# A change to a kernel

A Trainium2 kernel in raw Bass. Each change is traced through the code before it is run; then its result is given, and at the end why.

## The inputs

From the reference program:

~~~python
kernel_name = 'mk_perceiver_d2_seqx_r8_3d9806'
~~~

The reference program's inputs, by name, type and shape:

~~~text
x: float32 [32, 32, 128]
ctx_1024: float32 [32, 257, 128]
L0_attn_Wk: float32 [128, 128]
L0_attn_Wv: float32 [128, 128]
L0_attn_Wr: float32 [128, 128]
L0_attn_Wo: float32 [128, 128]
L0_attn_time_decay: float32 [128]
L0_attn_time_first: float32 [128]
L0_attn_time_mix_key: float32 [128]
L0_attn_time_mix_value: float32 [128]
L0_attn_time_mix_receptance: float32 [128]
L0_ffn_shared_up: float32 [512, 128]
L0_ffn_shared_gate: float32 [512, 128]
L0_ffn_shared_down: float32 [128, 512]
L0_ffn_routed_up: float32 [7, 512, 128]
L0_ffn_routed_gate: float32 [7, 512, 128]
L0_ffn_routed_down: float32 [7, 128, 512]
L0_ffn_router_w: float32 [7, 128]
L1_xattn_w1: float32 [128, 512]
L1_xattn_b1: float32 [512]
L1_xattn_w2: float32 [512, 128]
L1_xattn_b2: float32 [128]
L1_xattn_g1: float32 [128]
L1_xattn_beta1: float32 [128]
L1_xattn_g2: float32 [128]
L1_xattn_beta2: float32 [128]
L1_xattn_g3: float32 [128]
L1_xattn_beta3: float32 [128]
L1_attn_Wq: float32 [128, 128]
L1_attn_bq: float32 [128]
L1_attn_Wk: float32 [128, 128]
L1_attn_bk: float32 [128]
L1_attn_Wv: float32 [128, 128]
L1_attn_bv: float32 [128]
L1_attn_Wo: float32 [128, 128]
L1_attn_bo: float32 [128]
L1_attn_Whel: float32 [16, 64, 8]
L1_attn_bhel: float32 [16, 64]
L1_ffn_gate: float32 [128, 16]
L1_ffn_W1: float32 [16, 128, 256]
L1_ffn_b1: float32 [16, 256]
L1_ffn_W2: float32 [16, 256, 128]
L1_ffn_b2: float32 [16, 128]
~~~

## The kernel

This version passes the check below. Parts that the changes do not touch are left out, as marked.

~~~python
import math
from contextlib import ExitStack
import concourse.bass as bass
from concourse import mybir
F32 = mybir.dt.float32
F32R = mybir.dt.float32r
BF16 = mybir.dt.bfloat16
I32 = mybir.dt.int32
ALU = mybir.AluOpType
ACT = mybir.ActivationFunctionType
AX = mybir.AxisListType
P = 128
NSEQ, T, D = 32, 32, 128
NT = NSEQ * T // P
HT = NT // 2
# ... lines 16 to 18 left out
S = 257
EPS = 1e-5
# ... lines 21 to 30 left out
MATS = [("Wk", D), ("Wv", D), ("Wr", D), ("Wo", D), ("router", NE0 - 1), ("dw1", FFD), ("dw2", FFD),
        ("WqE", D), ("WkE", D), ("WvT", D), ("WoT", D), ("Whel", NH // 2 * 2 * P), ("WqD", 4 * P), ("WkD", 4 * P),
        ("gate", NE1)]
ROWS = [("g1", D), ("be1", D), ("g2", D), ("be2", D), ("g3", D), ("be3", D), ("b2", D), ("bv", D), ("bo", D)]
CONSTS = [("ident", P), ("causal", P), ("seq4", SPT), ("slot4", SPT * HD), ("biaslo", 1), ("maskA", 1), ("maskB", 1),
# ... lines 36 to 46 left out
def build(nc, d):
    with ExitStack() as ctx:
        def sb(name, shape, dt=F32):
            return ctx.enter_context(nc.sbuf_tensor(name, shape, dt))
        def sem(name):
            return ctx.enter_context(nc.semaphore(name))
        turn = [ctx.enter_context(nc.psum_tensor(f"turn{k}", [P, 512], F32)) for k in range(2)]
        pair = [ctx.enter_context(nc.psum_tensor(f"pair{k}", [P, 2, 512], F32)) for k in range(3)]
        bank = [turn[k][:, :] for k in range(2)] + [pair[k][:, j, :] for k in range(3) for j in range(2)]
# ... lines 56 to 64 left out
        X = sb("X", [P, NT, D])
        Y = sb("Y", [P, NT, D])
        Y2b = sb("Y2b", [P, NT * D + 8])
        Y2 = Y2b[:, 0:NT * D].rearrange("p (t h) -> p t h", t=NT)
        YT = sb("YT", [P, NT * P])
        st = sb("st", [P, NT, 6])
        mv = sb("mv", [P, NT, 2])
        ve, ry, rt = sb("ve", [P, NT]), sb("ry", [P, NT]), sb("rt", [P, NT])
# ... lines 73 to 100 left out
        def slot(k, n=1):
            return work[:, k * HN:(k + n) * HN]
        def vcol(name, k=0, n=1):
            return vec[:, VEC_AT[name][0] + k:VEC_AT[name][0] + k + n]
        def mcol(name, k=0, n=None):
            a, w = MAT_AT[name]
            return mat[:, a + k:a + k + (w if n is None else n)]
        def rcol(name):
            return row[:, ROW_AT[name][0]:ROW_AT[name][0] + D]
        def ccol(name):
            return con[:, CON_AT[name][0]:CON_AT[name][0] + CON_AT[name][1]]
        def half(buf, h):
            return buf[:, h * HT:(h + 1) * HT, :].rearrange("p t h -> p (t h)")
# ... lines 114 to 117 left out
        ident = ccol("ident")
        cprobs = lambda t: work[:, t * 260:t * 260 + S]
        cpT = lambda t: work[:, 2200 + t * 256:2200 + (t + 1) * 256]
        rmix = lambda h, g: slot(3 * h + g)
        rexp = lambda h, k: slot(6 + 4 * h + k)
        mo, tdt = slot(15), slot(16)
# ... lines 124 to 128 left out
        act_out = [slot(1), slot(2)]
        moe_copy = lambda h: slot(5 + h)
        g3f = arena_r[0:3 * NE1, 18 * HN:20 * HN]
        mb2_parts = [arena_r[0:3 * NE1, 20 * HN + k * D:20 * HN + (k + 1) * D] for k in range(2)]
        sprob, spT, smask = (lambda h: slot(11 + h)), (lambda h: slot(13 + h)), (lambda h: slot(15 + h))
        hid = lambda h: slot(4 * h, 4)
# ... lines 135 to 146 left out
        sq = lambda m: slot(4 + 2 * (m % 2), 2)
        n2 = lambda m: slot(8 + m % 2)
        sx, ex, ets = (lambda u: slot(10 + u % 2)), (lambda u: slot(12 + u % 2)), (lambda u: slot(14 + u % 2))
        oT = lambda h: slot(16)
        hsum, hm = (lambda u: hstat[:, 16 * (u % 2):16 * (u % 2) + 16]), hstat[:, 32:48]
        vb_at = [Y2b[:, 0:HN], wraw[:, 0:HN], arena[:, 30 * HN:31 * HN], arena[:, 31 * HN:32 * HN],
                 Y2b[:, HN:2 * HN], wraw[:, HN:2 * HN], wraw[:, 2 * HN:3 * HN], slot(17)]
# ... lines 154 to 158 left out
        HEL_HI = 11
        def whel(b, par):
            buf, b = (wh[0], b) if b < HEL_HI else (wl[0], b - HEL_HI)
            at = b * P + T * (1 - par)
            return buf[:, at:at + P]
        first_pair = arena[:, 26 * HN:28 * HN]
        def parts_of(w):
            return gpart[:, 0:NT * 3 * w].rearrange("p (t n) -> p t n", t=NT)
        x_loaded, con_loaded, par_loaded, zl_loaded = sem("x_loaded"), sem("con_loaded"), sem("par_loaded"), sem("zl_loaded")
        zT_loaded, z_loaded = ([sem(f"{n}_loaded{t}") for t in range(NT)] for n in ("zT", "z"))
        rw_loaded = sem("rw_loaded")
        z_turned, z_copied = sem("z_turned"), sem("z_copied")
        TURN_AT = [(2, 3), (6, 7)]
        dve_step, act_step, pool_step = sem("dve_step"), sem("act_step"), sem("pool_step")
        const_ready = sem("const_ready")
        eps_ready, n_var, n_inv = sem("eps_ready"), sem("n_var"), sem("n_inv")
        tok_ready = sem("tok_ready")
        tr_done = sem("tr_done")
        feat_ready = sem("feat_ready")
        y_hi, y_lo, y_lo2 = sem("y_hi"), sem("y_lo"), sem("y_lo2")
        c_scores, c_max, c_probs, c_key, c_ptr, c_pT, c_out, c_x = (
            sem("c_" + n) for n in ("scores", "max", "probs", "key", "ptr", "pT", "out", "x"))
        r_decay = sem("r_decay")
        r_omt, r_w, r_kvr, r_er, r_arg, r_relu, r_exp, r_rw, r_out = (
            sem("r_" + n) for n in ("omt", "w", "kvr", "er", "arg", "relu", "exp", "rw", "out"))
        m_logits, m_shift, m_exp, m_parts, m_gT, m_g3, m_gf, m_b2 = (
            sem("m_" + n) for n in ("logits", "shift", "exp", "parts", "gT", "g3", "gf", "b2"))
        LOGITS, MIXED_OUT = [bank[0], bank[6]], [bank[2], bank[6]]
# ... lines 187 to 192 stand in the diff
        h_s, h_sxa, h_sxd, h_sub, h_exp, h_sum, h_et, h_ets, h_pv, h_o, h_out, h_x = (
            sem("h_" + n) for n in ("s", "sxa", "sxd", "sub", "exp", "sum", "et", "ets", "pv", "o", "out", "x"))
        moe = [{n: sem(f"moe{k}_{n}") for n in (
            "wload", "whi", "wsplit", "gbc", "xcm", "xch", "xcp", "gate", "mm", "act", "mul", "hi", "prod", "down",
            "copied", "back", "x")} for k in range(2)]
        stored = sem("stored")
        NF0, NF1 = FF0 // P, FF1 // P
        STEPS0 = [(k, h, f) for k in range(2) for h in range(2) for f in range(NF0)]
        STEPS1 = [(k, h, f) for k in range(4) for h in range(2) for f in range(NF1)]
        GBC0, GATE0, UP0 = bank[0], bank[2], [bank[3], bank[4], bank[5], bank[1]]
        UP1 = bank[2:6]
        BACK = [bank[0], bank[3]]
        LAST0, LAST1 = ((len(s) - n - 1, len(s) - 1) for s, n in ((STEPS0, NF0), (STEPS1, NF1)))
        FREE0 = {"mul": 2, "prod": 4, "down": 2, "xcm": 2, "mm": 2 * NF0, "act": 1}
        FREE1 = {"mul": 2 * NF1, "prod": 4, "down": 4, "act": 4}
        SUMMED = [[len(s) * (n - 1) + at + 1 + free["down"] for at in last]
                  for s, n, last, free in ((STEPS0, NE0 // 2, LAST0, FREE0), (STEPS1, NE1 // 4, LAST1, FREE1))]
        WC = FF0
        WCH0, WCH1 = W0C // WC, W1C // WC
        ph4 = [b[:, 0:HN] for b in ph] + [b[:, W1C:W1C + HN] for b in wh]
        pl4 = [b[:, 0:HN] for b in pl] + [b[:, W1C:W1C + HN] for b in wl]
        def bodies(eng, n, body, peeled=0):
            for i in range(peeled):
# ... lines 216 to 223 left out
        def _(sp):
            xv = d["x"].rearrange("(t p) h -> p t h", p=P)
            sp.dma_start(X[:, :, :], xv).then_inc(x_loaded, 16)
# ... lines 227 to 253 left out
            for s in range(4):
                j, k = s // 2, s % 2
                for g in range(4):
                    pr = 2 * g + k
                    hd = 2 * pr + j
                    to = slice(64 * j + T, 64 * j + 2 * T)
# ... lines 260 to 278 left out
            for h in range(2):
                sp.wait_ge(moe[1]["x"], h + 1)
                sp.dma_start(ov[:, h * HT:(h + 1) * HT, :], X[:, h * HT:(h + 1) * HT, :]).then_inc(stored, 16)
            sp.wait_ge(stored, 32)
        @block.tensor
        def _(pe):
            turns = [0]
            def turn4(src):
                n = turns[0]
                turns[0] += 1
                pe.wait_ge(tok_ready, n + 1)
                if n >= 2:
                    pe.wait_ge(feat_ready, n - 1)
                for i in range(HT):
                    last = pe.transpose(blk(bank[n % 2], i), src(i), ident)
# ... lines 294 to 299 left out
            def cross(call, between=None):
# ... lines 301 to 312 left out
                def turn_probs(t):
# ... lines 314 to 318 left out
                    for c in range(2):
                        last = pe.transpose(blk(b, c), blk(cprobs(t), c), ident)
# ... lines 321 to 347 left out
            def logits(name, ne, call, tiles):
                for t in tiles:
                    last = pe.matmul(LOGITS[call][:, t * NE1:t * NE1 + ne], blk(YT, t), mcol(name), start=True, stop=True)
# ... lines 351 to 358 left out
            def turn_back(m, h):
                pe.wait_ge(m["copied"], h + 1)
                for i in range(HT):
                    last = pe.transpose(blk(BACK[h], i), blk(moe_copy(h), i), ident)
# ... lines 363 to 367 left out
            def moe0():
# ... lines 369 to 376 left out
                def gate(i, q):
                    k, h, f = STEPS0[q % len(STEPS0)]
                    pe.wait_ge(m["act"], len(STEPS0) * i + q + FREE0["act"])
                    a, cols = slice(f * P, (f + 1) * P), slice(h * HN, (h + 1) * HN)
                    mm3(GATE0, wh[k][:, a], wl[k][:, a], yTh[:, cols], yTl[:, cols], True, True)\
                        .then_inc(m["gate"], 1)
                def value(q, xh, xl):
                    k, h, f = STEPS0[q % len(STEPS0)]
                    b = slice(FF0 + f * P, FF0 + (f + 1) * P)
                    mm3(UP0[q % 4], wh[k][:, b], wl[k][:, b], xh, xl, True, True).then_inc(m["mm"], 1)
                def shared_value(q):
                    cols = slice(STEPS0[q][1] * HN, (STEPS0[q][1] + 1) * HN)
# ... lines 389 to 404 left out
                def down(i, q, whole):
# ... lines 406 to 408 left out
                    c = slice(2 * FF0 + f * P, 2 * FF0 + (f + 1) * P)
# ... lines 410 to 421 left out
                def first_values():
                    pe.sem_inc(m["mm"], FREE0["mm"])
                    pe.sem_inc(m["down"], FREE0["down"])
# ... lines 425 to 441 left out
            def moe1():
                m = moe[1]
                pe.sem_inc(m["down"], FREE1["down"])
# ... lines 445 to 451 left out
                def up(i, q):
                    k, h, f = STEPS1[q % len(STEPS1)]
                    base = len(STEPS1) * i
                    cols = slice(h * HN, (h + 1) * HN)
# ... lines 456 to 458 left out
                    a = slice((k % 2) * 2 * FF1 + f * P, (k % 2) * 2 * FF1 + (f + 1) * P)
                    mm3(UP1[q % 4], wh[1 - k // 2][:, a], wl[1 - k // 2][:, a], yTh[:, cols], yTl[:, cols], True, True)\
                        .then_inc(m["mm"], 1)
                def down(i, q, whole):
                    k, h, f = STEPS1[q]
                    pe.wait_ge(m["prod"], len(STEPS1) * i + q + 1 + FREE1["prod"])
                    c = slice((k % 2) * 2 * FF1 + FF1 + f * P, (k % 2) * 2 * FF1 + FF1 + (f + 1) * P)
# ... lines 466 to 495 left out
            def turn_rows(t):
                pe.wait_ge(zT_loaded[t], 16)
                for k in range(2):
                    for i in range(4):
                        b, c = SPT * t + 2 * k + i // 2, i % 2
                        last = pe.transpose(blk(bank[TURN_AT[t][k]], i), zT[:, b, c * P:(c + 1) * P], ident)
# ... lines 502 to 506 left out
            for h in range(2):
                n = turn4(lambda i: Y[:, h * HT + i, :])
# ... lines 509 to 517 left out
            n = turn4(lambda i: Y[:, i, :])
# ... lines 519 to 521 left out
            n = turn4(lambda i: Y[:, HT + i, :])
# ... lines 523 to 532 left out
            for h in range(2):
                if h == 1:
                    idle(7, 7)
                pe.wait_ge(r_rw, h + 1)
                for i in range(HT):
                    last = pe.matmul(blk(MIXED_OUT[h], i), blk(rw(h), i), mcol("Wo"), start=True, stop=True)
                last.then_inc(r_out, 1)
                if h == 1:
                    first_values()
                idle((19, 8)[h], 7)
                n = turn4(lambda i: Y[:, h * HT + i, :])
                idle(2, 7)
                pe.wait_ge(feat_ready, n)
                logits("router", NE0 - 1, 0, range(h * HT, (h + 1) * HT))
            first_gates()
            turn_gates(3 * NE0, 0)
            main()
            for h in range(2):
                idle((7, 5)[h], 5)
                n = turn4(lambda i: Y[:, h * HT + i, :])
                idle(2, 5)
                pe.wait_ge(feat_ready, n)
                for i in range(HT):
                    y = blk(yt(h), i)
# ... lines 557 to 562 stand in the diff
                pe.wait_ge(feat_ready, n)
                for i in range(HT):
                    last = pe.matmul(blk(bank[6 + h], i), blk(spT(h), i), Y[:, h * HT + i, :], start=True, stop=True)
                last.then_inc(a_out, 1)
            def turn_half(h):
                return turn4(lambda i: Y2[:, h * HT + i, :])
            def other_turns(t):
                if t == 2:
                    pe.wait_ge(feat_ready, turn_half(1))
                if t == NT:
                    idle(16, 2)
                    turn_half(0)
            idle(18, 5)
            n = turn_half(0)
            idle(2, 5)
            pe.wait_ge(feat_ready, n)
            cross(1, other_turns)
            for h in range(2):
                if h == 1:
                    turn_half(1)
                pe.wait_ge(feat_ready, 13 + h)
                for f in range(FFD // P):
                    u = h * (FFD // P) + f
# ... lines 586 to 589 left out
                    pe.matmul(bank[2 + u % 2], blk(mcol("dw1"), f), yt(h), start=True, stop=True).then_inc(f_h, 1)
                pe.wait_ge(f_relu, (h + 1) * (FFD // P))
                pe.wait_ge(c_pT, 2 * NT)
                for i in range(HT):
                    for f in range(FFD // P):
                        last = pe.matmul(blk(bank[4 + h], i), blk(hid(h), f * HT + i), blk(mcol("dw2"), f),
                                         start=f == 0, stop=f == FFD // P - 1)
                last.then_inc(f_out, 1)
            def dots(u, w):
                h, g = HEL[u]
                cols = slice(h * HN, (h + 1) * HN)
# ... lines 601 to 629 left out
            def score(u, p):
# ... lines 631 to 639 left out
                for i in range(2):
                    cols = slice((2 * p + i) * P, (2 * p + i + 1) * P)
                    for k in range(2):
                        for j in range(2):
                            o = pair[2][:, j, (2 * i + k) * P:(2 * i + k + 1) * P]
                            rows = slice(64 * j, 64 * j + 64)
                            pe.matmul(o, rot(4 * u + k)[rows, cols], rot(4 * u + 2 + k)[rows, cols],
                                      start=True, stop=False, skip_group_check=True)
                        for j in range(2):
                            o = pair[2][:, j, (2 * i + k) * P:(2 * i + k + 1) * P]
                            rows = slice(64 * j, 64 * j + 64)
# ... lines 651 to 653 left out
            def turn_weights(u):
# ... lines 655 to 660 left out
                for i in range(HT):
                    last = pe.transpose(blk(bank[0], i), blk(ex(u), i), ident)
# ... lines 663 to 675 left out
            def values(t, b):
                by_slot = mcol("WvT").rearrange("p (g s x) -> p s g x", g=4, s=4)
# ... lines 678 to 683 left out
            def turn_results(h):
                if h == 0:
                    pe.wait_ge(h_ets, 5)
                turn4(lambda i: Y[:, h * HT + i, :])
            def project_out(h):
# ... lines 689 to 691 left out
                for i in range(HT):
                    last = pe.matmul(blk(bank[1], i), blk(oT(h), i), mcol("WoT"), start=True, stop=True)
                last.then_inc(h_out, 1)
            n = turn4(lambda i: Y[:, i, :])
# ... lines 696 to 704 left out
            for u in range(len(HEL) + 2):
# ... lines 706 to 721 left out
                if u == 1:
                    pe.wait_ge(h_dk, 3)
                    turn4(lambda i: Y[:, HT + i, :])
# ... lines 725 to 735 left out
            for h in range(2):
# ... lines 737 to 739 left out
                n = turn4(lambda i: Y[:, h * HT + i, :])
# ... lines 741 to 745 left out
        def _(act):
            count = {"turn": 0, "step": 0, "norm": 0}
            def step(ins):
                count["step"] += 1
                ins.then_inc(act_step, 1)
                act.wait_ge(act_step, count["step"])
            def copy_turned(dst):
# ... lines 753 to 755 left out
                act.activation(dst, bank[n % 2], ACT.Copy).then_inc(feat_ready, 1)
            def inverse_std(*halves):
                hs = slice(halves[0] * HT, (halves[-1] + 1) * HT)
                count["norm"] += 1
                act.wait_ge(n_var, count["norm"])
                step(act.activation(ry[:, hs], mv[:, hs, 1], ACT.Ln, bias=eps[:, :]))
                act.activation(ry[:, hs], ry[:, hs], ACT.Exp, scale=-0.5).then_inc(n_inv, 1)
            def round_turned(h):
                act.wait_ge(feat_ready, count["turn"])
                c = slice(h * HN, (h + 1) * HN)
                act.activation(yTh[:, c], YT[:, c], ACT.Copy).then_inc(y_hi, 1)
            def weights_hi(m, load, k, c, free):
# ... lines 768 to 770 left out
                cols = slice(c * WC, (c + 1) * WC)
                act.activation(wh[k][:, cols], wraw[:, cols], ACT.Copy).then_inc(m["whi"], 1)
# ... lines 773 to 777 left out
            def copy_rows(t):
                for k in range(2):
                    act.wait_ge(z_turned, 2 * t + k + 1)
                    act.activation(rows_of(t, k), bank[TURN_AT[t][k]], ACT.Copy).then_inc(z_copied, 1)
# ... lines 782 to 795 left out
            for g, (w, mix) in enumerate((("Wk", "tmk"), ("Wv", "tmv"), ("Wr", "tmr"))):
                act.activation(mix_w(0, g), mcol(w), ACT.Copy, scale=vcol(mix)).then_inc(r_w, 1)
                act.activation(mix_w(1, g), mcol(w), ACT.Copy, scale=omt[:, g:g + 1]).then_inc(r_w, 1)
# ... lines 799 to 822 left out
            def copy_sum(m, h):
                act.wait_ge(m["down"], SUMMED[m is moe[1]][h])
                act.activation(moe_copy(h), bank[6 + h], ACT.Copy).then_inc(m["copied"], 1)
            def body0(i, last):
# ... lines 827 to 834 left out
                for q in range(len(STEPS0)):
# ... lines 836 to 841 left out
                    if f == 1 and not (last and un == 3) and not (peeled and un == 0):
                        act.wait_ge(m["xcm"], 4 * i + un + FREE0["xcm"])
                        act.wait_ge(m["mm"], NF0 * (4 * i + un) + FREE0["mm"])
                        act.activation(xch[(un + 1) % 2][:, :], GBC0, ACT.Copy).then_inc(m["xch"], 1)
                    c = q % (2 * NF0) - 2
                    if 0 <= c < WCH0 and not (last and k == 1):
                        weights_hi(m, 2 * i + k + 1, (k + 1) % 2, c, 2 * NF0 * (2 * i + k) + FREE0["down"])
                    act.wait_ge(m["mul"], base + q + 1 + FREE0["mul"])
                    act.wait_ge(m["down"], base + q + FREE0["down"] - 1)
                    if last and q == len(STEPS0) - 1:
                        act.preload_act_table_set(LN_EXP)
                    act.activation(ph[q % 2][:, :], UP0[q % 4], ACT.Copy).then_inc(m["hi"], 1)
                    if last and q == len(STEPS0) - NF0:
                        copy_sum(m, 0)
            m = moe[0]
            act.sem_inc(m["act"], FREE0["act"])
            act.preload_act_table(ACT.Silu)
            bodies(act, NE0 // 2, body0, 1)
            copy_sum(m, 1)
            for h in range(2):
                inverse_std(h)
                copy_turned(yt(h))
            for h in range(2):
                act.wait_ge(a_masked, h + 1)
                for i in range(HT):
                    t = h * HT + i
                    last = act.activation(blk(sprob(h), i), blk(smask(h), i), ACT.Exp, bias=nmx[:, t:t + 1],
                                          scale=scale, accum_out=ssum[:, t:t + 1])
# ... lines 870 to 875 stand in the diff
            inverse_std(1)
            for t in range(NT):
                act.wait_ge(c_max, t + 1)
                act.activation(cprobs(t), bank[2 + t % 2][:, 0:S], ACT.Exp, bias=nmx[:, t:t + 1], scale=scale,
                               accum_out=ssum[:, t:t + 1]).then_inc(c_probs, 1)
                if t == 2:
                    copy_turned(yt(1))
            inverse_std(0)
            for h in range(2):
                copy_turned(yt(h))
                act.wait_ge(c_key, 2 * NT)
                for f in range(FFD // P):
                    u = h * (FFD // P) + f
                    act.wait_ge(f_h, u + 1)
                    act.activation(hid(h)[:, f * HN:(f + 1) * HN], bank[2 + u % 2], ACT.Relu,
                                   bias=vcol("db1", f)).then_inc(f_relu, 1)
                    if f == 0:
                        inverse_std(1 - h)
            def squares(m):
                if m >= 2:
                    act.wait_ge(h_n2, m - 1)
                for j in range(2):
                    n = 2 * m + j
# ... lines 899 to 904 left out
            def extract(u, p):
# ... lines 906 to 908 left out
                for j in (2, 3):
                    rows = slice(T * j, T * j + T)
                    last = act.activation(own_scores(u, p, rows), own_banks(rows), ACT.Copy)
# ... lines 912 to 933 left out
            for u in range(len(HEL) + 2):
# ... lines 935 to 949 left out
                if u >= 2:
# ... lines 951 to 953 left out
                    act.activation(ets(u - 2), bank[0], ACT.Copy).then_inc(h_ets, 1)
# ... lines 955 to 971 left out
            act.sem_inc(m["act"], FREE1["act"])
# ... lines 973 to 987 left out
            def body1(i, last):
                m, base = moe[1], len(STEPS1) * i
                for q in range(len(STEPS1)):
                    act.wait_ge(m["mul"], base + q + 1 + FREE1["mul"])
                    act.wait_ge(m["down"], base + q - 3 + FREE1["down"])
                    act.activation(ph4[q % 4], UP1[q % 4], ACT.Copy).then_inc(m["hi"], 1)
# ... lines 994 to 997 left out
            for h in range(2):
                act.wait_ge(m_g3, 3 + h)
                c = slice(h * HN, (h + 1) * HN)
                act.activation(g3f[:, c], g3b[0:3 * NE1, c], ACT.Copy).then_inc(m_gf, 1)
# ... lines 1002 to 1005 left out
        def _(pool):
# ... lines 1007 to 1009 left out
            pool.memset(eps[:, :], EPS).then_inc(eps_ready, 1)
            pool.memset(ck[:, :], LN2 * 10)
            pool.memset(hc[:, :], 0.0)
            pool.memset(mcol("Whel"), 0.0).then_inc(h_zero, 1)
            pool.wait_ge(con_loaded, 16)
            pool.tensor_copy(identb[:, :], ident)
# ... lines 1016 to 1022 left out
            pool.tensor_tensor(omt[:, :], omt[:, :], vcol("tmk", 0, 3), ALU.subtract).then_inc(r_omt, 1)
            pool.wait_ge(par_loaded, 4 * 16)
            pool.sem_inc(const_ready, 1)
            def y_rest(h, n):
                pool.wait_ge(y_hi, n)
                c = slice(h * HN, (h + 1) * HN)
                pool.tensor_tensor(yTl[:, c], YT[:, c], yTh[:, c].bitcast(F32), ALU.subtract).then_inc(y_lo, 1)
            def weights_lo(m, nch, load, k):
                for c in range(nch):
                    cols = slice(c * WC, (c + 1) * WC)
                    pool.wait_ge(m["whi"], nch * load + c + 1)
                    pool.tensor_tensor(wl[k][:, cols], wraw[:, cols], wh[k][:, cols].bitcast(F32), ALU.subtract)\
# ... lines 1035 to 1043 left out
            pool.wait_ge(tok_ready, 8)
# ... lines 1045 to 1051 left out
            pool.tensor_scalar(hc[:, 0:8], hc[:, 0:8], m_bias, None, ALU.add).then_inc(pool_step, 1)
            pool.wait_ge(strips_loaded, 64 * 16)
            whole = HEL_HI * P + T
            parts = [(wh[0][:, 0:whole], mcol("Whel", 0, whole)), (wl[0][:, 0:5 * P], mcol("Whel", HEL_HI * P, 5 * P))]
            for w, raw in parts:
                pool.tensor_scalar(w, raw, m_third, None, ALU.mult).then_inc(pool_step, 1)
            pool.wait_ge(pool_step, 4)
            pool.tensor_scalar(hc[:, 8:16], hc[:, 0:8], m_second, None, ALU.mult)
            pool.tensor_scalar(hc[:, 24:28], hc[:, 4:8], m_even, None, ALU.mult)
            strips = [(xch[0][:, :], xcl[0][:, :], mcol("WqD")), (xch[1][:, :], xcl[1][:, :], mcol("WkD"))]
# ... lines 1062 to 1064 left out
            for w, raw in parts:
                pool.tensor_tensor(w, raw, w.bitcast(F32), ALU.subtract)
            for hi, lo, w in strips:
                last = pool.tensor_tensor(lo, w, hi.bitcast(F32), ALU.subtract)
            last.then_inc(h_w, 1)
            def stack_q(u):
                pool.wait_ge(h_dq, u + 1)
                s = two_rows(stack(u, 0))
                pool.tensor_tensor(s, by_parity(dot_q(u)), s.bitcast(F32), ALU.subtract).then_inc(h_qs, 1)
            def add_squares(m):
# ... lines 1075 to 1078 left out
                pool.tensor_tensor(n2(m).rearrange("p (j m) -> p j m", j=2), s4[:, :, 0], s4[:, :, 1], ALU.add)\
                    .then_inc(h_n2, 1)
            def pair_hi(src, k, c):
                cols = slice(c * WC, (c + 1) * WC)
                own_wait(pool)
                pool.tensor_copy(wh[1 - k][:, cols], src[:, cols]).then_inc(moe[1]["whi"], 1)
            def pair_lo(src, load, k, c):
                cols = slice(c * WC, (c + 1) * WC)
                pool.wait_ge(moe[1]["whi"], WCH1 * load + c + 1)
                pool.tensor_tensor(wl[1 - k][:, cols], src[:, cols], wh[1 - k][:, cols].bitcast(F32), ALU.subtract)\
# ... lines 1089 to 1092 left out
            pool.tensor_tensor(mb2_parts[1], mb2[:, :], mb2_parts[0].bitcast(F32), ALU.subtract).then_inc(m_b2, 1)
# ... lines 1094 to 1121 left out
        def _(dve):
            count = {"step": 0, "norm": 0}
            def step(ins):
                count["step"] += 1
                ins.then_inc(dve_step, 1)
                dve.wait_ge(dve_step, count["step"])
            def statistics(halves, src):
                ts = range(halves[0] * HT, (halves[-1] + 1) * HT)
                for t in ts:
                    last = dve.bn_stats(st[:, t, :], src[:, t, :])
                step(last)
                for t in ts:
                    last = dve.bn_aggr(mv[:, t, :], st[:, t, :])
                count["norm"] += 1
                last.then_inc(n_var, 1)
                return count["norm"]
            def layernorm(halves, src, dst, after=None):
                normal(halves, src, dst, statistics(halves, src), after)
            def normal(halves, src, dst, n, after=None):
                hs = slice(halves[0] * HT, (halves[-1] + 1) * HT)
                dve.wait_ge(n_var, n)
                v, r, w = ve[:, hs], ry[:, hs], rt[:, hs]
                step(dve.tensor_scalar(v, mv[:, hs, 1], EPS, None, ALU.add))
                dve.wait_ge(n_inv, n)
                step(dve.tensor_tensor(w, r, r, ALU.mult))
                step(dve.scalar_tensor_tensor(w, w, -0.5, v, ALU.mult, ALU.mult))
                step(dve.scalar_tensor_tensor(r, w, 1.5, r, ALU.add, ALU.mult))
                for h in halves:
                    for t in range(h * HT, (h + 1) * HT):
                        last = dve.tensor_scalar(dst[:, t, :], src[:, t, :], mv[:, t, 0:1], ry[:, t:t + 1],
                                                 ALU.subtract, ALU.mult)
                    if after is None:
                        last.then_inc(tok_ready, 1)
# ... lines 1155 to 1166 stand in the diff
                    step(dve.tensor_reduce(nmx[:, t:t + 1], bank[2 + t % 2][:, 0:S], AX.X, ALU.max))
                    dve.tensor_scalar(nmx[:, t:t + 1], nmx[:, t:t + 1], -float(D) ** -0.5, None, ALU.mult)\
                        .then_inc(c_max, 1)
                def last_key(t):
                    v, weight = (X, Y2)[call][:, t, :], cprobs(t)[:, S - 1:S]
                    if call == 1:
                        step(dve.reciprocal(ssum[:, t:t + 1], ssum[:, t:t + 1]))
                        step(dve.tensor_tensor(pkey[:, t:t + 1], weight, ssum[:, t:t + 1], ALU.mult))
                        weight = pkey[:, t:t + 1]
                    dve.scalar_tensor_tensor(v, zkey[:, t, :], weight, v, ALU.mult, ALU.add).then_inc(c_key, 1)
                def result(t):
                    dve.wait_ge(c_key, NT * call + t + 1)
                    dve.wait_ge(c_out, NT * call + t + 1)
                    o = bank[6 + t % 2]
                    if call == 0:
                        dve.tensor_tensor(X[:, t, :], o[:, 0:D], X[:, t, :], ALU.add).then_inc(c_x, 1)
                    else:
                        dve.scalar_tensor_tensor(Y2[:, t, :], o[:, 0:D], ssum[:, t:t + 1], Y2[:, t, :],
                                                 ALU.mult, ALU.add).then_inc(c_x, 1)
                if call == 1:
                    top(0)
                    top(1)
                for t in range(NT + 2):
# ... lines 1190 to 1203 left out
            def second_rest(n):
                dve.wait_ge(y_hi, n)
                dve.tensor_tensor(yTl[:, HN:2 * HN], yt(1), yTh[:, HN:2 * HN].bitcast(F32), ALU.subtract).then_inc(y_lo2, 1)
            def over_experts(v, ne):
                return v[:, :].rearrange("p (t a) -> p t a", a=1).to_broadcast([P, NT, ne])
            def shifted_logits(ne, r0, call):
                dve.wait_ge(m_logits, 2 * call + 2)
                lg = LOGITS[call][:, 0:NT * NE1].rearrange("p (t e) -> p t e", e=NE1)[:, :, 0:ne]
                step(dve.tensor_reduce(gs1[:, :], lg, AX.X, ALU.max))
                dve.tensor_tensor(gq[:, :, r0:r0 + ne], lg, over_experts(gs1, ne), ALU.subtract).then_inc(m_shift, 1)
                dve.wait_ge(m_shift, call + 1)
            def keep_top(k, ne, r0, rev, call):
                pv, qv, rv = (b[:, :, r0:r0 + ne] for b in (gp, gq, gr))
                order = ccol(rev).rearrange("p (a e) -> p a e", a=1).to_broadcast([P, NT, ne])
                for j in range(k):
                    if j == 0:
                        step(dve.scalar_tensor_tensor(rv, qv, 0.0, order, ALU.is_equal, ALU.mult))
                    else:
                        step(dve.tensor_reduce(gs1[:, :], qv, AX.X, ALU.max))
                        step(dve.tensor_tensor(rv, qv, over_experts(gs1, ne), ALU.is_equal))
                        step(dve.tensor_tensor(rv, rv, order, ALU.mult))
                    if j == 1 and call == 0:
                        step(dve.tensor_reduce(gs2[:, :], pv, AX.X, ALU.add))
                    step(dve.tensor_reduce(gs1[:, :], rv, AX.X, ALU.max))
# ... lines 1228 to 1230 left out
                    step(dve.scalar_tensor_tensor(qv, rv, NEG, qv, ALU.mult, ALU.add))
                step(dve.scalar_tensor_tensor(pv, qv, 0.5 * NEG, pv, ALU.is_lt, ALU.mult))
                step(dve.tensor_reduce(gs1[:, :], pv, AX.X, ALU.add))
            def routing_parts(w, call, meanwhile=None):
# ... lines 1235 to 1237 left out
                step(dve.tensor_tensor(r, g, p3[0], ALU.subtract))
                step(dve.tensor_copy(p3[1], r))
                step(dve.tensor_tensor(r, r, p3[1], ALU.subtract))
# ... lines 1241 to 1243 left out
                for h in range(2):
                    dve.wait_ge(m_gT, 2 * call + h + 1)
                    src = GATES_T[call][h][0:3 * w, 0:HN]
                    c = slice(h * HN, (h + 1) * HN)
                    dve.tensor_copy(g3b[0:3 * w, c], src).then_inc(m_g3, 1)
            def add_experts(m, h):
                dve.wait_ge(m["back"], h + 1)
                dve.tensor_tensor(half(X, h), BACK[h], half(X, h), ALU.add).then_inc(m["x"], 1)
            dve.wait_ge(x_loaded, 16)
            layernorm((0, 1), X, Y)
            in_strip = ident.rearrange("p (s x) -> p s x", x=T)
            dve.wait_ge(h_zero, 1)
            dve.wait_ge(con_loaded, 16)
            for m, v in ((m_even, in_strip[:, 0:4:2, 0:8]), (m_odd, in_strip[:, 1:4:2, 0:8]), (m_second, in_strip[:, :, 8:16]),
                         (m_third, in_strip[:, :, 16:24]), (m_bias, in_strip[:, :, 24:T]), (m_rest, in_strip[:, :, 25:26])):
                dve.tensor_reduce(m, v, AX.XY, ALU.add).then_inc(h_mask, 1)
            dve.wait_ge(h_mask, 6)
            dve.tensor_tensor(m_third, m_third, m_rest, ALU.add).then_inc(h_mask, 1)
            dve.wait_ge(zl_loaded, 16 * SPT)
            var = [0, 0]
            def first_half(t):
                if t == 5:
                    dve.wait_ge(c_x, HT)
                    var[0] = statistics((0,), X)
                if t == NT:
                    normal((0,), X, Y, var[0])
            cross(0, first_half)
            var[1] = statistics((1,), X)
# ... lines 1272 to 1275 left out
            step(dve.tensor_scalar(tdn[:, :], tdn[:, :], -1.0, None, ALU.mult))
            newseq = ccol("newseq").rearrange("p (a t) -> p a t", a=1).to_broadcast([P, SPH, T])
            step(dve.tensor_tensor(step_bias[:, 0:1], tdn[:, :], vcol("tf"), ALU.add))
            dve.tensor_scalar(step_bias[:, 1:2], step_bias[:, 0:1], -1.0, None, ALU.mult)
            step(dve.tensor_scalar(tdt.rearrange("p (b t) -> p b t", t=T), newseq, tdn[:, :], None, ALU.add))
            normal((1,), X, Y, var[1])
            mx, num, den = (r[:, 1:HN + 1] for r in run)
            mxp, nump, denp = (r[:, 0:HN] for r in run)
            for h in range(2):
                K, past, kept = bank[2 + 3 * h], rexp(h, 0), rexp(h, 2)
                dve.wait_ge(r_kvr, 2 * h + 1)
                step(dve.tensor_tensor_scan(mx, tdt, K, NEG, ALU.add, ALU.max))
                step(dve.scalar_tensor_tensor(past, mxp, vcol("tf"), K, ALU.subtract, ALU.subtract))
# ... lines 1289 to 1291 left out
            def out_projected(h):
                dve.wait_ge(r_out, h + 1)
                step(dve.tensor_tensor(half(X, h), MIXED_OUT[h], half(X, h), ALU.add))
                var[h] = statistics((h,), X)
            for h in range(2):
# ... lines 1297 to 1300 left out
                step(dve.tensor_tensor(kv, E2S, V, ALU.mult))
                dve.tensor_tensor_scan(num, E1S, kv, 0.0, ALU.mult, ALU.add)
                dve.tensor_tensor_scan(den, E1S, E2S, 0.0, ALU.mult, ALU.add)
# ... lines 1304 to 1306 left out
                step(dve.tensor_tensor(top, E, V, ALU.mult))
                dve.tensor_tensor(later(top), later(nump), later(top), ALU.add)
                step(dve.tensor_tensor(later(E), later(denp), later(E), ALU.add))
                if h == 1:
                    normal((0,), X, Y, var[0])
                dve.wait_ge(r_er, h + 1)
                step(dve.scalar_tensor_tensor(mo, rmix(h, 2), 1.0, E, ALU.add, ALU.mult))
                step(dve.reciprocal(mo, mo))
                dve.tensor_tensor(rw(h), top, mo, ALU.mult).then_inc(r_rw, 1)
            out_projected(1)
            normal((1,), X, Y, var[1])
            dve.wait_ge(const_ready, 1)
            m = moe[0]
            dve.sem_inc(m["mul"], FREE0["mul"])
            dve.sem_inc(m["prod"], FREE0["prod"])
            dve.sem_inc(m["xcm"], FREE0["xcm"])
# ... lines 1323 to 1325 left out
            step(dve.scalar_tensor_tensor(gs1[:, :], gs2[:, :], 1e-9, gs1[:, :], ALU.mult, ALU.add))
            step(dve.reciprocal(gs1[:, :], gs1[:, :]))
            step(dve.tensor_tensor(gp[:, :, 1:NE0], gp[:, :, 1:NE0], over_experts(gs1, NE0 - 1), ALU.mult))
            def scale_input(un, g):
                dve.wait_ge(m["gbc"], g + 1)
                dve.tensor_tensor(GBC0, GBC0, yt(un % 2), ALU.mult).then_inc(m["xcm"], 1)
            def input_lo(un, g):
                dve.wait_ge(m["xch"], g + 1)
                dve.tensor_tensor(xcl[un % 2][:, :], GBC0, xch[un % 2][:, :].bitcast(F32), ALU.subtract)\
                    .then_inc(m["xcp"], 1)
            def gated(i, q):
# ... lines 1337 to 1340 left out
                dve.tensor_tensor(up, act_out[q % 2], up, ALU.mult).then_inc(m["mul"], 1)
# ... lines 1342 to 1352 left out
            def body0(i, last):
                for q in range(len(STEPS0)):
# ... lines 1355 to 1357 left out
                    dve.tensor_tensor(pl[q % 2][:, :], UP0[q % 4], ph[q % 2][:, :].bitcast(F32), ALU.subtract)\
# ... lines 1359 to 1364 left out
            for h in range(2):
                add_experts(m, h)
                dve.wait_ge(m["x"], h + 1)
                normal((h,), X, Y, statistics((h,), X))
            for h in range(2):
                hs = slice(h * HT, (h + 1) * HT)
                s3 = smask(h).rearrange("p (t k) -> p t k", t=HT)
                causal = ccol("causal").rearrange("p (a k) -> p a k", a=1).to_broadcast([P, HT, P])
                dve.wait_ge(a_scores, h + 1)
                step(dve.tensor_tensor(s3, bank[2 + h].rearrange("p (t k) -> p t k", t=HT), causal, ALU.add))
                step(dve.tensor_reduce(nmx[:, hs], s3, AX.X, ALU.max))
                dve.tensor_scalar(nmx[:, hs], nmx[:, hs], -float(D) ** -0.5, None, ALU.mult).then_inc(a_masked, 1)
            for h in range(2):
                hs = slice(h * HT, (h + 1) * HT)
                dve.wait_ge(tok_ready, 9 + h)
                step(dve.reciprocal(ssum[:, hs], ssum[:, hs]))
            def attended(h):
                dve.wait_ge(a_out, h + 1)
                for i in range(HT):
                    t = h * HT + i
                    last = dve.scalar_tensor_tensor(Y2[:, t, :], blk(bank[6 + h], i), ssum[:, t:t + 1], Y[:, t, :],
                                                    ALU.mult, ALU.add)
                last.then_inc(a_y2, 1)
# ... lines 1388 to 1398 stand in the diff
                if t == 6:
                    dve.wait_ge(c_x, NT + HT)
                    norm2(0, statistics((0,), Y2))
            cross(1, other_norms)
            norm2(1, statistics((1,), Y2))
            def decoder_sum(h):
                dve.wait_ge(tok_ready, 13 + h)
# ... lines 1406 to 1418 stand in the diff
            var[1] = decoder_end(1, var[1])
            def keys(u):
                dve.wait_ge(h_hk, u + 1)
                if u >= 3:
                    dve.wait_ge(h_s, 2 * u - 4)
                dve.tensor_scalar(dot_k(u, 1), bank[1], k_bias(u % 4), m_odd, ALU.add, ALU.mult)
                s = two_rows(stack(u, 1))
                dve.scalar_tensor_tensor(s, by_parity(bank[1]), k_bias(u % 4), s.bitcast(F32), ALU.add, ALU.subtract)\
                    .then_inc(h_dk, 1)
            def extract(u, p):
                dve.wait_ge(h_s, 2 * u + p + 1)
                if u >= 2:
                    dve.wait_ge(h_exp, u - 1)
                for j in (0, 1):
                    rows = slice(T * j, T * j + T)
                    last = dve.tensor_copy(own_scores(u, p, rows), own_banks(rows))
                last.then_inc(h_sxd, 1)
            def normalise(m):
                dve.wait_ge(h_inv, m + 1)
                if m >= 4:
                    dve.wait_ge(h_s, 2 * (m // 2) - 2)
                for j in range(2):
                    n = 2 * m + j
                    inv = n2(m)[:, j * 256:(j + 1) * 256].rearrange("p (b s) -> p b s", s=T // 2)
                    for c in range(2):
                        out = rot(n).rearrange("p (b c s) -> p c b s", c=2, s=T // 2)[:, c]
                        src = bank[2 + n % 4][:, c * 256:(c + 1) * 256].rearrange("p (b s) -> p b s", s=T // 2)
                        last = dve.scalar_tensor_tensor(out, inv, (QF, 1.0)[m % 2] * 1e12, src, ALU.min, ALU.mult)
                    last.then_inc(h_norm, 1)
            def value_blocks(t, b):
                dve.wait_ge(h_v, HT if t < HT else t + 1)
                keep = ccol("slot4").rearrange("p (a s x) -> p a s x", a=1, s=4).to_broadcast([P, 4, 4, HD])
                for j in range(SPT):
                    v = b[:, 32 * j:32 * j + 32].rearrange("p (g a x) -> p g a x", g=4, a=1).to_broadcast([P, 4, 4, HD])
                    last = dve.tensor_tensor(vb(t).rearrange("p (g b s x) -> p b g s x", g=4, b=4, s=4)[:, j], v, keep,
                                             ALU.mult)
                last.then_inc(h_vb, 1)
            def softmax_shift(u):
                dve.wait_ge(h_sxd, 2 * u + 2)
                dve.wait_ge(h_sxa, 2 * u + 2)
                s3 = sx(u).rearrange("p (g t) -> p g t", t=T)
                step(dve.tensor_reduce(hm, s3, AX.X, ALU.max))
                top = hm.rearrange("p (g a) -> p g a", a=1).to_broadcast([P, NH, T])
                dve.tensor_tensor(s3, s3, top, ALU.subtract).then_inc(h_sub, 1)
            def softmax_sum(u):
                dve.wait_ge(h_exp, u + 1)
                r = hsum(u)
                step(dve.tensor_reduce(r, ex(u).rearrange("p (g t) -> p g t", t=T), AX.X, ALU.add))
                dve.reciprocal(r, r).then_inc(h_sum, 1)
            def result(u):
                h, g = HEL[u]
                dve.wait_ge(h_pv, u + 1)
                dve.wait_ge(h_sum, u + 1)
                for j in range(SPT):
                    rows = slice(T * j, T * j + T)
                    inv = hsum(u)[rows, :].rearrange("p (i s a) -> p i s a", i=4, a=1).to_broadcast([T, HT, 4, HD])
                    src = bank[1][rows, :].rearrange("p (i b s x) -> p b i s x", i=4, b=4, s=4)[:, j]
                    out = Y[rows, h * HT:(h + 1) * HT, g * 32:(g + 1) * 32].rearrange("p i (s x) -> p i s x", s=4)
                    last = dve.tensor_tensor(out, src, inv, ALU.mult)
# ... lines 1478 to 1487 stand in the diff
            dve.wait_ge(h_w, 1)
            keys(0)
            for t in range(HT):
                value_blocks(t, blk(bank[6], t))
            for u in range(len(HEL) + 2):
                if 1 <= u <= len(HEL):
                    extract(u - 1, 0)
                if u >= 2:
                    softmax_sum(u - 2)
                if u + 1 < len(HEL):
                    keys(u + 1)
                if u == 7:
                    add_out(0)
                if 1 <= u <= len(HEL):
                    extract(u - 1, 1)
                if 2 <= u <= 5:
# ... lines 1504 to 1509 stand in the diff
                if 1 <= u <= len(HEL):
                    softmax_shift(u - 1)
                if u == 0:
# ... lines 1513 to 1518 stand in the diff
            dve.sem_inc(m["mul"], FREE1["mul"])
            dve.sem_inc(m["prod"], FREE1["prod"])
            dve.wait_ge(h_x, 2)
            layernorm((1,), X, Y)
            second_rest(6)
            shifted_logits(NE1, 0, 1)
            keep_top(TOP1, NE1, 0, "rev1", 1)
            step(dve.tensor_scalar(gs1[:, :], gs1[:, :], 1e-12, None, ALU.max))
            step(dve.reciprocal(gs1[:, :], gs1[:, :]))
            step(dve.tensor_tensor(gp[:, :, :], gp[:, :, :], over_experts(gs1, NE1), ALU.mult))
            routing_parts(NE1, 1)
            def weigh(i, q):
                base = len(STEPS1) * i
                k, h, f = STEPS1[q % len(STEPS1)]
                dve.wait_ge(m["act"], base + q + 1 + FREE1["act"])
                if f == 0:
                    dve.wait_ge(m["gbc"], 8 * i + q // NF1 + 1)
                dve.tensor_tensor(UP1[q % 4], act_out[q % 2], bank[h], ALU.mult).then_inc(m["mul"], 1)
            def body1(i, last):
                for q in range(len(STEPS1)):
                    if not last or q + 1 < len(STEPS1):
                        weigh(i, q + 1)
                    dve.wait_ge(m["hi"], len(STEPS1) * i + q + 1)
                    dve.tensor_tensor(pl4[q % 4], UP1[q % 4], ph4[q % 4].bitcast(F32), ALU.subtract)\
# ... lines 1543 to 1547 left out
def kernel(**inputs):
# ... lines 1549 to 1589 left out
    mats = {"Wk": a["L0_attn_Wk"], "Wv": a["L0_attn_Wv"], "Wr": a["L0_attn_Wr"], "Wo": a["L0_attn_Wo"],
            "router": a["L0_ffn_router_w"].T, "dw1": a["L1_xattn_w1"], "dw2": chunks(a["L1_xattn_w2"]),
            "WqE": a["L1_attn_Wq"].T, "WkE": a["L1_attn_Wk"].T, "WvT": a["L1_attn_Wv"][slot_feats].T,
            "WoT": a["L1_attn_Wo"].T[slot_feats], "Whel": whel, "WqD": strips(a["L1_attn_Wq"]),
            "WkD": strips(a["L1_attn_Wk"]), "gate": a["L1_ffn_gate"]}
    rows = {"g1": a["L1_xattn_g1"], "be1": a["L1_xattn_beta1"], "g2": a["L1_xattn_g2"], "be2": a["L1_xattn_beta2"],
            "g3": a["L1_xattn_g3"], "be3": a["L1_xattn_beta3"], "b2": a["L1_xattn_b2"],
            "bv": a["L1_attn_bv"][slot_feats], "bo": a["L1_attn_bo"]}
# ... lines 1598 to 1605 left out
    consts = {"ident": np.eye(P), "causal": np.where(same & (tok[None, :] <= tok[:, None]), 0, NEG),
# ... lines 1607 to 1641 left out
~~~

## The check

Each version is built for the chip and then run in the instruction-level simulator with its race detector on. The run must end, and the outputs must be finite and agree with the reference within bounds. A version can fail by a data race, a semaphore race, a deadlock, NaN or inf, wrong values, a read of memory that it has not written, or a refusal by the build. The simulator fills memory that was never written with NaN and refuses most reads of bytes that still belong to an earlier tile. The race detector takes semaphore waits and drains, with what follows from them, as order. Queue order serves between TensorE's matmuls and transposes, except in the row-tile case below; on another engine it does not order a compute instruction's write after an earlier compute instruction's read, whatever the distance. It also counts as data races, when nothing orders them, two engines on one PSUM bank and 32-partition quadrant, reads included; two matmuls from different row tiles of one tiling mode into one bank and quadrant; and two Pool instructions in which different Q7 cores both read or both write the same 16 partitions, the cores being counted from each operand's start partition. A wait on an engine's compute instruction covers its earlier compute instructions. Most reads of SBUF or PSUM bytes last written under another tensor's name are refused, padding included.

## Change 1, to the kernel above

~~~diff
--- before.py
+++ after.py
@@ -187,6 +187,7 @@
         GATES_T = [[b.bitcast(BF16) for b in two] for two in (bank[6:8], bank[0:2])]
         a_scores, a_masked, a_out, a_y2 = (sem("a_" + n) for n in ("scores", "masked", "out", "y2"))
         f_h, f_relu, f_out, f_sum = (sem("f_" + n) for n in ("h", "relu", "out", "sum"))
+        h_bvt, h_bvc, h_bvo, h_bvx = (sem("h_" + n) for n in ("bvt", "bvc", "bvo", "bvx"))
         h_w, h_zero, h_mask, strips_loaded, qk_loaded = (sem(n) for n in ("h_w", "h_zero", "h_mask", "strips_loaded", "qk_loaded"))
         h_hel, h_sq, h_n2, h_inv, h_norm, h_d, h_dq, h_hk, h_qs, h_dk, h_v, h_vb = (
             sem("h_" + n) for n in ("hel", "sq", "n2", "inv", "norm", "d", "dq", "hk", "qs", "dk", "v", "vb"))
@@ -557,6 +558,11 @@
                     last = pe.matmul(blk(bank[2 + h], i), y, y, start=True, stop=True)
                 last.then_inc(a_scores, 1)
             for h in range(2):
+                if h == 0:
+                    pe.transpose(bank[4][:, 0:P], rcol("bv"), ident).then_inc(h_bvt, 1)
+                else:
+                    pe.wait_ge(h_bvc, 1)
+                    pe.matmul(bank[4][:, P:2 * P], slot(9)[:, 0:P], mcol("WoT"), start=True, stop=True).then_inc(h_bvo, 1)
                 idle((3, 8)[h], 5)
                 n = turn4(lambda i: blk(sprob(h), i))
                 idle(2, 5)
@@ -870,6 +876,8 @@
                 last.then_inc(tok_ready, 1)
                 if h == 0:
                     copy_turned(spT(0))
+                    act.wait_ge(h_bvt, 1)
+                    act.activation(slot(9)[:, 0:P], bank[4][:, 0:P], ACT.Copy).then_inc(h_bvc, 1)
             copy_turned(spT(1))
             inverse_std(0)
             copy_turned(yt(0))
@@ -1155,12 +1163,24 @@
                     else:
                         step(last)
                         after(h)
+            def normal_affine(h, buf, n, g, dst, shift):
+                ts = range(h * HT, (h + 1) * HT)
+                hs = slice(h * HT, (h + 1) * HT)
+                dve.wait_ge(n_var, n)
+                v, r, w = ve[:, hs], ry[:, hs], rt[:, hs]
+                dve.tensor_scalar(v, mv[:, hs, 1], EPS, None, ALU.add)
+                for t in ts:
+                    last = dve.scalar_tensor_tensor(buf[:, t, :], buf[:, t, :], mv[:, t, 0:1], rcol(g), ALU.subtract, ALU.mult)
+                step(last)
+                dve.wait_ge(n_inv, n)
+                step(dve.tensor_tensor(w, r, r, ALU.mult))
+                step(dve.scalar_tensor_tensor(w, w, -0.5, v, ALU.mult, ALU.mult))
+                step(dve.scalar_tensor_tensor(r, w, 1.5, r, ALU.add, ALU.mult))
+                for t in ts:
+                    last = dve.scalar_tensor_tensor(dst[:, t, :], buf[:, t, :], ry[:, t:t + 1], shift(t), ALU.mult, ALU.add)
+                return last
             def along(name):
                 return rcol(name).rearrange("p (a h) -> p a h", a=1).to_broadcast([P, HT, D])
-            def affine(h, buf, g, b):
-                v = buf[:, h * HT:(h + 1) * HT, :]
-                step(dve.tensor_tensor(v, v, along(g), ALU.mult))
-                return dve.tensor_tensor(v, v, along(b), ALU.add)
             def cross(call, between=None):
                 def top(t):
                     dve.wait_ge(c_scores, NT * call + t + 1)
@@ -1388,11 +1408,13 @@
                 dve.wait_ge(a_y2, h + 1)
                 return statistics((h,), Y2)
             def norm1(h, n):
-                normal((h,), Y2, Y2, n, lambda h: affine(h, Y2, "g1", "be1").then_inc(tok_ready, 1))
+                normal_affine(h, Y2, n, "g1", Y2, lambda t: rcol("be1")).then_inc(tok_ready, 1)
             def norm2(h, n):
-                normal((h,), Y2, Y2, n, lambda h: affine(h, Y2, "g2", "be2").then_inc(tok_ready, 1))
+                normal_affine(h, Y2, n, "g2", Y2, lambda t: rcol("be2")).then_inc(tok_ready, 1)
             norm1(0, attended(0))
             var[1] = attended(1)
+            dve.wait_ge(h_bvo, 1)
+            dve.tensor_tensor(rcol("bo"), bank[4][:, P:2 * P], rcol("bo"), ALU.add).then_inc(h_bvx, 1)
             def other_norms(t):
                 if t == 0:
                     norm1(1, var[1])
@@ -1406,13 +1428,14 @@
                 dve.wait_ge(tr_done, 13 + h)
                 v = Y2[:, h * HT:(h + 1) * HT, :]
                 step(dve.tensor_tensor(v, v, along("b2"), ALU.add))
+                xv = X[:, h * HT:(h + 1) * HT, :]
+                dve.tensor_tensor(xv, xv, along("be3"), ALU.add)
                 dve.wait_ge(f_out, h + 1)
                 dve.tensor_tensor(half(Y2, h), bank[4 + h], half(Y2, h), ALU.add).then_inc(f_sum, 1)
                 dve.wait_ge(f_sum, h + 1)
                 return statistics((h,), Y2)
             def decoder_end(h, n):
-                normal((h,), Y2, Y2, n, lambda h: step(affine(h, Y2, "g3", "be3")))
-                step(dve.tensor_tensor(half(X, h), half(Y2, h), half(X, h), ALU.add))
+                step(normal_affine(h, Y2, n, "g3", X, lambda t: X[:, t, :]))
                 return statistics((h,), X)
             normal((0,), X, Y, decoder_end(0, decoder_sum(0)))
             var[1] = decoder_sum(1)
@@ -1478,10 +1501,10 @@
                 last.then_inc(h_o, 1)
                 if g == 3:
                     dve.wait_ge(h_o, u + 1)
-                    v = Y[:, h * HT:(h + 1) * HT, :]
-                    dve.tensor_tensor(v, v, along("bv"), ALU.add).then_inc(tok_ready, 1)
-                    xv = X[:, h * HT:(h + 1) * HT, :]
-                    step(dve.tensor_tensor(xv, xv, along("bo"), ALU.add))
+                    dve.sem_inc(tok_ready, 1)
+            def add_bias(h):
+                xv = X[:, h * HT:(h + 1) * HT, :]
+                step(dve.tensor_tensor(xv, xv, along("bo"), ALU.add))
             def add_out(h):
                 dve.wait_ge(h_out, h + 1)
                 dve.tensor_tensor(half(X, h), bank[1], half(X, h), ALU.add).then_inc(h_x, 1)
@@ -1504,6 +1527,7 @@
                     value_blocks(HT + u - 2, blk(bank[0], u - 2))
                 if u == 9:
                     var[0] = statistics((0,), X)
+                    add_bias(1)
                 if u < len(HEL):
                     normalise(2 * u)
                     normalise(2 * u + 1)
@@ -1513,6 +1537,8 @@
                     normal((1,), X, Y, var[1])
                 if u >= 2:
                     result(u - 2)
+                if u == 6:
+                    add_bias(0)
             normal((0,), X, Y, var[0])
             add_out(1)
             m = moe[1]
~~~

### Trace

1. Hunks, in order.
- Sems: adds `h_bvt`, `h_bvc`, `h_bvo`, `h_bvx`.
- PE attention loop: h=0 transposes `rcol("bv")` into bank[4] columns 0:128; h=1 waits `h_bvc` and multiplies `slot(9)[:, 0:P]` by `mcol("WoT")` into bank[4] columns 128:256.
- ACT: after `copy_turned(spT(0))`, waits `h_bvt`, copies bank[4] to slot(9).
- DVE: adds `normal_affine`, removes `affine`.
- `norm1`/`norm2` use it on Y2; DVE adds bank[4] into `rcol("bo")`.
- `decoder_sum` adds be3 to X; `decoder_end` writes X directly.
- `result` at g==3: the bv and bo adds go, and `dve.sem_inc(tok_ready, 1)` replaces the increment.
- `add_bias(1)` at u==9, `add_bias(0)` at u==6.

2. Semaphore supply. Printed semaphores: 4 loads, 16 for zT and z, 1 for rw, 2 for z, 3 steps, 1 const, 3 for eps/var/inv, 3 for tok/tr/feat, 3 for y, 8 c, 1+9 r, 8 m, 4 a, 4 f, 5, 12, 12, 34 moe, 1 stored: 134. Four more give 138, below the 256 of the Trainium skill's overview. The new names do not collide with any in the two `h_` lists.

3. Bias algebra. The old result was (Y + bv)·WoT + bo. `rcol("bv")` holds the same row on every partition, since `along` uses it per token. Its transpose holds bv[k] on partition k in all 128 columns. The matmul computes lhsT.T @ rhs, so out[p, n] = sum over k of bv[k]·WoT[k, n] for every p. Host code orders bv and the rows of WoT both by `slot_feats`. Adding that product to bo gives the same sum.

4. Are bv and WoT loaded when PE reads them? Pool waits `par_loaded` at 64 and increments `const_ready`; DVE waits it before MoE0, and the tok_ready increments PE waits on afterwards come later on DVE. The DMA lines that assign row and mat to semaphores are left out, so which load carries WoT is not visible. rcol g1 and be1 were read by DVE in this same stretch, and no separate printed wait precedes `mcol("WoT")` in the visible part of `project_out`.

5. Is bank[4] free at the transpose? It was `UP0[1]`. ACT reads it for `ph` and increments hi; DVE waits hi, reads it for `pl` and increments prod; the downs follow, then `copy_sum`, back, `add_experts`, the norm and its tok_ready. PE passed `turn4` and feat_ready on that norm before the scores. Reads of bank[4] are therefore ordered before the transpose. BACK is banks 0 and 3, the scores are in 2 and 3, turns in 0 and 1, outputs in 6 and 7.

6. The handoff. PE h=0: transpose, h_bvt=1. ACT waits 1, reads bank[4], writes slot(9), h_bvc=1. PE h=1 waits 1 before writing columns 128:256, so no PE write meets the ACT read in that bank. It also orders the slot(9) RAW. h_bvo=1, then DVE reads. Could the waits form a cycle? ACT's h_bvt wait follows `copy_turned(spT(0))`, which needs PE's h=0 turn; the transpose is issued before that turn. PE's h=1 wait needs only ACT's h=0 work. No cycle.

7. Who next writes bank[4]? FFN output `bank[4 + h]`, and probably `turn_probs`, whose bank line is left out. Nothing waits `h_bvx`, so is DVE's read ordered before cross(1)'s turns? In cross(1) DVE runs `top(0)` after the bo add; its `c_max` increment is on a later DVE instruction and so covers the earlier read. ACT waits c_max before writing cprobs and increments c_probs. PE's transpose consumes cprobs, so its producer chain passes through c_max. The unwaited semaphore loses nothing there.

8. slot(9) is work columns 4608:5120 (HN=512). During attention the printed users are 11 to 16. cprobs ends at 7*260+257=2077, cpT at 2200+2048=4248, hid covers slots 0 to 7. The next printed user is n2(1)=slot(9), Pool, far after h_bvo was waited by DVE. rexp(0,3), in the RWKV phase, would be slot(9), but rexp is used only with k from 0 to 2. Aliases in lines 124 to 146 that are left out cannot be tested. Element type is that of the other fp32 work slots beside WoT.

9. bo RAW. DVE writes `rcol("bo")` and `add_bias` reads it at u==6. The Trainium skill warns that the DRAIN after every DVE op does not make such a read safe. Many `step` waits lie between, the first in `top(0)`, and each covers the earlier write. Operand legality: one PSUM input and one SBUF input, both from partition 0.

10. `normal_affine` algebra: buf becomes (x − mean)·g, then buf·r + shift, equal to the old (x−mean)·r·g + b. Newton steps are unchanged. Hazards: n_var n is waited before mv is read; `v` and the buf writes precede `step(last)`, which covers all of them. ACT writes ry[:, hs] meanwhile, DVE reads ry only after n_inv. ACT reads mv and DVE reads mv, both reads of SBUF.

11. The buf write now precedes the n_inv wait. Does another engine still read Y2? norm1: Y2 has just been written by `attended`. norm2(0): waits c_x NT+4; PE's turn_half(0) preceded the scores behind it. norm2(1): c_x complete likewise follows turn_half(1). decoder_end: `decoder_sum` waits tr_done 13+h, which is the later transpose of that half. All closed.

12. Decoder. X += be3 in `decoder_sum` carries no increment. The next DVE instruction increments f_sum and `dve.wait_ge(f_sum, h + 1)` covers the X write too, before `decoder_end` reads X. The final op reads and writes X[:, t, :] at the same addresses. `step` closes it before `statistics((h,), X)`. Result: X + LN·g3 + be3, as before. Earlier reads of X half h by DVE, in the norm after MoE0, lie behind many steps.

13. `result` at g==3: result(3) runs at u=5, result(7) at u=9. DVE waits h_o = 4 or 8, the increment of the last Y write, then `sem_inc(tok_ready)`. The write is complete when the count rises, and each half still gives one increment, so turn numbering stands. ACT's tok_ready increments at 9 and 10 are unaffected.

14. Did the removed `step` protect anything? After result(3), `softmax_sum(5)` writes hsum(1) at u=7, which result(3) read; u=6 has `softmax_sum(4)` and `softmax_shift(5)` steps, so those cover it. After result(7), `normal((0,), ...)` steps before writing Y half 0; PE's read of that half precedes h_out 1, waited by add_out(0) at u=7.

15. `add_bias` timing. Half 0: u=6, stepped, before add_out(0) at u=7 and statistics at u=9. Half 1: at u=9, stepped, before add_out(1) after the loop and layernorm((1,)). Half 1's earlier reader, normal at u=0, is behind steps. Each half gets bo exactly once, before its statistics.

16. Weighing. Nothing fails on the printed lines. The riskiest access is the new use of bank[4], closed by h_bvc on one side and the c_max/c_probs chain on the other. The remainder is the unseen load of WoT and possible hidden aliases of slot(9). The forecast is a pass.

Verdict before the run: it passes the check (chance of passing: 86 in 100).

### Result

The version passed the check. It also gave the right result on a Trainium2 chip.

## Why change 1 passed

A near version failed with a data race:

~~~text
PsumBankConflict: PSUM bank conflict (core 0): DVE READ(pair1) and the earlier PE WRITE(pair1) both use PSUM bank 4, partitions 0-31, and nothing orders them: the earlier instruction is PE instruction #1067 and engine DVE is only synchronized with PE instructions through #1059.
Prior Instruction I-1479 :  PE Matmult out=[dt.float32@pair1_set+128:[[1024, 128], [1, 128]]] in=[dt.float32@mat_set+1031:[[5143, 128], [1, 128]], dt.float32@work_set+128:[[9224, 128], [1, 128]]] start_tensor_calc=True stop_tensor_calc=False tile_size=(128, 128) tile_position=(0, 0) 
[cut]
~~~

From that version to this one:

~~~diff
--- before.py
+++ after.py
@@ -1414,4 +1414,6 @@
             norm1(0, attended(0))
             var[1] = attended(1)
+            dve.wait_ge(h_bvo, 1)
+            dve.tensor_tensor(rcol("bo"), bank[4][:, P:2 * P], rcol("bo"), ALU.add).then_inc(h_bvx, 1)
             def other_norms(t):
                 if t == 0:
@@ -1429,7 +1431,4 @@
                 xv = X[:, h * HT:(h + 1) * HT, :]
                 dve.tensor_tensor(xv, xv, along("be3"), ALU.add)
-                if h == 0:
-                    dve.wait_ge(h_bvo, 1)
-                    dve.tensor_tensor(rcol("bo"), bank[4][:, P:2 * P], rcol("bo"), ALU.add).then_inc(h_bvx, 1)
                 dve.wait_ge(f_out, h + 1)
                 dve.tensor_tensor(half(Y2, h), bank[4 + h], half(Y2, h), ALU.add).then_inc(f_sum, 1)
~~~

The weak place is bank 4. The bias product sits in `bank[4][:, P:2 * P]`, and `bank[4 + h]` is also the decoder's output bank.

In the near version DVE read that product inside `decoder_sum`, before `dve.wait_ge(f_out, h + 1)`. The message names the PE write `pair1_set+128`, with inputs `mat_set+1031` and `work_set+128`. Four D-wide matrices, the router and dw1 precede dw2 in `MATS`, so this is very likely the `mcol("dw2")` matmul into block 1 of `bank[4]`, the very columns of the product. DVE was synchronized only through #1059, the write was #1067, and no PE wait covered the read (`h_bvx` has no printed waiter).

Here the read follows `var[1] = attended(1)`. DVE then issues `norm1(1, var[1])` and the norm2 calls, whose `tok_ready` increments come later on DVE. PE meets those of `norm1(1, var[1])` and `norm2(0, ...)` in `pe.wait_ge(tok_ready, n + 1)` of `turn4` before the decoder's matmuls. A wait on a compute instruction covers earlier compute instructions of the same engine, so the read is finished. For the attention probabilities the chain runs through `c_max` and `c_probs`; PE's wait there is left out.

The rule comes from the check and the message; the Trainium skill also makes two engines on one bank and quadrant a hardware error.

The trace in hindsight. The forecast was right. Step 7 decided it: it asked who next writes `bank[4]` and closed the unwaited `h_bvx` through `c_max`, though PE's wait inside `turn_probs` and that bank line are left out. The printed `tok_ready` chain for the dw2 matmuls was available and not used. Steps 4 and 8 left doubts on the load of WoT and on aliases of slot(9); the pass settles both for the simulator, and the right chip result agrees. Steps 13 and 14 took the order of `HEL` from an unprinted line.

To carry over. When a PSUM bank is borrowed for a side result, find the bank's next writer on PE and check that a wait on the reading engine, at or after the read, comes before that write; moving the read later can lose that order.
